# A change to a kernel

A Trainium2 kernel in raw Bass. Each change is traced through the code before it is run; then its result is given, and at the end why.

## The inputs

The reference program's inputs, by name, type and shape:

~~~text
x: float32 [16, 512, 128]
adj: float32 [16, 512, 512]
L0_gnn_eps: float32 [1]
L0_gnn_W1: float32 [128, 256]
L0_gnn_b1: float32 [256]
L0_gnn_W2: float32 [256, 128]
L0_gnn_b2: float32 [128]
L1_gnn_w_se: float32 [3, 128]
L1_gnn_b_se: float32 [3]
L1_gnn_conv1_w: float32 [128, 128, 1]
L1_gnn_bn1_g: float32 [128]
L1_gnn_bn1_b: float32 [128]
L1_gnn_bn1_m: float32 [128]
L1_gnn_bn1_v: float32 [128]
L1_gnn_conv2_w: float32 [128, 128, 17]
L1_gnn_bn2_g: float32 [128]
L1_gnn_bn2_b: float32 [128]
L1_gnn_bn2_m: float32 [128]
L1_gnn_bn2_v: float32 [128]
L1_gnn_w_msg: float32 [128, 128]
L1_gnn_b_msg: float32 [128]
L1_gnn_w_ih: float32 [384, 256]
L1_gnn_b_ih: float32 [384]
L1_gnn_w_hh: float32 [384, 128]
L1_gnn_b_hh: float32 [384]
L2_gnn_W: float32 [128, 128]
L2_gnn_a1: float32 [128]
L2_gnn_a2: float32 [128]
L2_gnn_g1: float32 [512]
L2_gnn_b1: float32 [512]
L2_gnn_g2: float32 [512]
L2_gnn_b2: float32 [512]
L2_gnn_g3: float32 [128]
L2_gnn_b3: float32 [128]
L3_gnn_W_w: float32 [128, 128]
L3_gnn_W_b: float32 [128]
L3_gnn_a_w: float32 [256]
L3_gnn_a_b: float32 [1]
~~~

## The kernel

This version passes the check below. Parts that the changes do not touch are left out, as marked.

~~~python
from contextlib import ExitStack
import numpy as np
import concourse.bass as bass
from concourse import mybir
P = 128
ALU = mybir.AluOpType
ACT = mybir.ActivationFunctionType
AX = mybir.AxisListType
F32 = mybir.dt.float32
F32R = mybir.dt.float32r
I32 = mybir.dt.int32
LN_EPS = 1e-5
# ... lines 13 to 21 left out
CI = {n: i for i, n in enumerate(COLS)}
ROWS = ["b2", "b_msg", "W_b"]
RI = {n: i for i, n in enumerate(ROWS)}
class Steps:
    def __init__(self, eng, sem, b, per_batch):
        self.eng, self.sem, self.base, self.per, self.k = eng, sem, b * per_batch, per_batch, 0
    def did(self, ins):
        ins.then_inc(self.sem, 1)
# ... lines 30 to 61 left out
def norm_shift(pool, st, t, zero):
# ... lines 63 to 65 left out
    st.did(pool.tensor_tensor(t.h[:, :], zero[:, :], t.a[:, :], ALU.subtract))
# ... lines 67 to 71 left out
def build(nc, x_tok, x_fm, adj_t, w1, w2, cols, rows, scal, masks, w_se, conv1, conv2, w_msg, w_ih, w_hh,
          l2_w, l2_wt, l3_w, l3_wt, ident_in, out):
    B, N, D = x_tok.shape
    C = N // P
# ... lines 76 to 79 left out
    M = N // 2
    L = M + PAD
    with ExitStack() as ctx:
        def sb(name, shape, dt=F32):
            return ctx.enter_context(nc.sbuf_tensor(name, shape, dt))
        def sem(name):
            return ctx.enter_context(nc.semaphore(name))
        x2_dram = nc.dram_tensor("x2_dram", (B, P, N), F32).ap()
        wh_dram = nc.dram_tensor("wh_dram", (B, P, C * D), F32).ap()
        hp_dram = nc.dram_tensor("hp_dram", (B, P, N), F32).ap()
# ... lines 90 to 94 left out
        bank = [*low, wide[:, 0, :], wide[:, 1, :], psum("bank7", [P, 512])]
        def tok(t):
            return t[:, :].rearrange("p (c d) -> p c d", c=C)
# ... lines 98 to 100 left out
        with ExitStack() as tmp:
# ... lines 102 to 106 left out
            w2s = tmp.enter_context(nc.sbuf_tensor("w2s", [P, 2, D], F32))
            wmsg = tmp.enter_context(nc.sbuf_tensor("wmsg", [P, D], F32))
# ... lines 109 to 120 left out
        PTs = [sb(f"PT{i}", [P, N]) for i in range(C)]
        ebc = [sb(f"ebc{i}", [P, N]) for i in range(2)]
# ... lines 123 to 129 left out
        tt1 = sb("tt1", [P, B, C])
# ... lines 131 to 143 left out
        ident = sb("ident", [P, P])
# ... lines 145 to 162 left out
        zero = sb("zero", [P, 1])
        gate = sb("gate", [P, 1])
        msg = sb("msg", [P, C, D])
        AT = sb("AT", [P, C, N])
        trT = sb("trT", [P, N])
        tzT = sb("tzT", [P, N])
# ... lines 169 to 173 left out
        whk = sb("whk", [P, C, D])
# ... lines 175 to 177 left out
        l3m = sb("l3m", [P, D + 1])
        v34c = sb("v34c", [P, 2])
        def norm_tiles(name):
            return NormTiles(bn=sb(name + "_bn", [P, C, 6]), mv=sb(name + "_mv", [P, C, 2]),
                             v=sb(name + "_v", [P, C]), y=sb(name + "_y", [P, C]),
                             h=sb(name + "_h", [P, C]), a=sb(name + "_a", [P, C]))
        na = norm_tiles("na")
        nb = norm_tiles("nb")
        lv = sb("lv", [P, C])
        lr = sb("lr", [P, C])
        lt = sb("lt", [P, C])
        mb = sb("mb", [P, B])
        mtot = sb("mtot", [P, 1])
        vare = sb("vare", [P, 1])
        mbc = sb("mbc", [P, B])
        mj = sb("mj", [P, C])
        vj = sb("vj", [P, C])
        s1 = sb("s1", [P, C])
        s1k = sb("s1k", [P, 2, C])
        st2 = st2_
        mv2 = sb("mv2", [P, C, 2])
        c2 = sb("c2", [P, C])
        d2 = sb("d2", [P, C])
        mv3 = sb("mv3", [P, 2])
        a3 = sb("a3", [P, 2])
        nmax = sb("nmax", [P, C])
        rsum = sb("rsum", [P, C])
        vu = sb("vu", [P, C])
# ... lines 206 to 219 stand in the diff
        s_adj = sem("s_adj")
        s_adj2 = sem("s_adj2")
        s_w2 = sem("s_w2")
        s_w3 = sem("s_w3")
        s_split = sem("s_split")
        s_x = sem("s_x")
        s_pre = sem("s_pre")
        s_prep = sem("s_prep")
        s_half = sem("s_half")
        s_agg = sem("s_agg")
        s_h0 = sem("s_h0")
        s_hid = sem("s_hid")
        s_hidr = sem("s_hidr")
        s_y = sem("s_y")
        s_xb = sem("s_xb")
        s_ysb = sem("s_ysb")
        s_ln1 = sem("s_ln1")
        s_st = {n: sem(f"s_stat{n}") for n in (1, 2)}
        s_rt = {n: sem(f"s_root{n}") for n in (1, 2)}
        s_x1t = sem("s_x1t")
        s_x1T = sem("s_x1T")
        s_s = sem("s_s")
        s_srow = sem("s_srow")
        s_slr = sem("s_slr")
        s_nsq = sem("s_nsq")
        s_nsqc = sem("s_nsqc")
        s_c1 = sem("s_c1")
        s_c1T = sem("s_c1T")
# ... lines 248 to 251 left out
        s_xnl = sem("s_xnl")
        s_msg = sem("s_msg")
        s_msgb = sem("s_msgb")
        s_msgr = sem("s_msgr")
        s_dist = sem("s_dist")
        s_exp = sem("s_exp")
        s_A = sem("s_A")
        s_cv = sem("s_cv")
        s_cvx = sem("s_cvx")
        s_xc = sem("s_xc")
        s_nmp = sem("s_nmp")
        s_xn = sem("s_xn")
        s_gate = sem("s_gate")
        s_gh = sem("s_gh")
        s_tr = sem("s_tr")
        s_tz = sem("s_tz")
        s_gru = sem("s_gru")
        s_n = sem("s_n")
        s_tv = sem("s_tv")
        s_ln2 = sem("s_ln2")
        s_x2t = sem("s_x2t")
        s_x2T = sem("s_x2T")
        s_wh = sem("s_wh")
        s_whk = sem("s_whk")
        s_ec = sem("s_ec")
        s_x2st = sem("s_x2st")
        s_whst = sem("s_whst")
# ... lines 279 to 285 stand in the diff
        PA = [yk[:].rearrange("p c d -> p (c d)"), x2k[:].rearrange("p c d -> p (c d)"), x1T[:, 0, :], x1T[:, 1, :]]
        block = ctx.enter_context(nc.Block())
        N_WLOAD = 13
        PRE_STEPS = 6 + 3 + RSQRT_STEPS + 4
        GATES = 4
        S_STEPS = 7
        def iterations(eng, iteration):
            iteration(0, 0, True, False)
            with eng.Fori(0, (B - 2) // 2) as i:
                iteration(i * 2 + 1, 1, False, False)
                iteration(i * 2 + 2, 0, False, False)
            iteration(B - 1, 1, False, True)
        s_ET = sem("s_ET")
        s_ETc = sem("s_ETc")
        s_eist = sem("s_eist")
        s_mbp = sem("s_mbp")
        s_ps = sem("s_ps")
        s_vp = sem("s_vp")
        s_lB = sem("s_lB")
        s_bB = sem("s_bB")
        s_eb = sem("s_eb")
        s_ml = sem("s_ml")
        s_mC = sem("s_mC")
        s_st2 = sem("s_st2")
        s_ebcC = sem("s_ebcC")
# ... lines 311 to 325 stand in the diff
        s_st3 = sem("s_st3")
        s_fold = sem("s_fold")
        s_l3p = sem("s_l3p")
        s_l3m = sem("s_l3m")
        s_hl = [sem(f"s_hl{i}") for i in range(2)]
        s_xl = [sem(f"s_xl{i}") for i in range(2)]
        s_elu = sem("s_elu")
        s_sum = sem("s_sum")
        s_y3f = sem("s_y3f")
        s_y3t = sem("s_y3t")
        s_ef = sem("s_ef")
        s_bs3 = sem("s_bs3")
        s_mv3 = sem("s_mv3")
        s_v3 = sem("s_v3")
        s_rt3 = sem("s_rt3")
        s_q = sem("s_q")
        s_efx = sem("s_efx")
        s_rf = sem("s_rf")
        s_g = sem("s_g")
        s_num = sem("s_num")
        s_numc = sem("s_numc")
        s_wd = sem("s_wd")
        s_wr = sem("s_wr")
        s_hw = sem("s_hw")
        s_y4 = sem("s_y4")
        s_bs4 = sem("s_bs4")
        s_mv4 = sem("s_mv4")
# ... lines 353 to 362 left out
        expo = [x2T, ebc[0][:, :]]
        y3T = [AT[:, i, :] for i in (0, 1)]
        gB = [tok(AT[:, i, :]) for i in (2, 3)]
        numT = [zT[:, i, :] for i in (0, 1)]
        y4 = [tok(zT[:, i, :]) for i in (2, 3)]
        hw = tok(PTs[0])
        outk = [outk_[:, :, :], tok(PTs[3])]
# ... lines 370 to 378 left out
        mv3k, var3, root3, rF, nb3, q3 = carve(PTs[1], (2 * B * C, B * C, B * C, B * C, B * C, 2 * B * C))
        mv4k, var4, root4, a4, nb4, eE = carve(PTs[2], (2 * B * C, B * C, B * C, B * C, B * C, B * C))
        fw, bn3, bn4 = carve(tzT, (3 * B * C, 2 * C * 6, 2 * C * 6))
# ... lines 382 to 409 left out
        def _(sp):
# ... lines 411 to 417 left out
            for dst, src in ((col[:], cols), (sc[:, :], scal.rearrange("(a r) -> a r", a=1).broadcast_to((P, 2))),
                             (raw(0, 2 * D), w1), (l2w[:], l2_w), (l3w[:], l3_w), (ident[:], ident_in),
                             (w2s[:], w2.rearrange("(h p) d -> p h d", p=P)),
                             (row[:, :, :], rows.rearrange("(a r) d -> a r d", a=1).broadcast_to((P, len(ROWS), D))),
# ... lines 422 to 434 left out
            def store_wh(b):
                sp.wait_ge(s_whk, 2 * (b + 1))
                sp.dma_start(wh_dram[b], whk[:].rearrange("p c d -> p (c d)")).then_inc(s_whst, 16)
            def sp_iteration(t, p, first, last):
                if not last:
                    sp.wait_ge(s_ysb, t + 1)
                    load_x(t + 1)
                if first:
                    sp.wait_ge(s_split, N_SPLIT)
                if not first:
                    if not last:
                        sp.wait_ge(s_adj, 16 * (t + 1))
                        load_adj(t + 1)
                    store_x2(t - 1)
                    store_wh(t - 1)
            iterations(sp, sp_iteration)
            store_x2(B - 1)
            store_wh(B - 1)
            sp.wait_ge(s_ETc, 1)
            sp.dma_start(ei_dram.rearrange("b a (c p) -> (b a c) p", p=P), ET[:]).then_inc(s_eist, 16)
            sp.wait_ge(s_eist, 16)
            sp.wait_ge(s_whst, 16 * B)
            sp.wait_ge(s_x2st, 16 * B)
            def load_ebc(b, p, s):
                sp.dma_start(ebc[p][:], ei_dram[b].broadcast_to((P, N))).then_inc(s, 16)
            load_ebc(0, 0, s_ebcC)
            sp.dma_start(whk[:].rearrange("p c d -> p (c d)"), wh_dram[0]).then_inc(s_whl, 16)
            sp.wait_ge(s_gate, GATES * B)
            with sp.Fori(0, WSLOTS) as i:
# ... lines 464 to 484 stand in the diff
                    sp.wait_ge(s_elu, 2 * (b - 1))
                sp.dma_start(hT[b % 2], hp_dram[b]).then_inc(s_hl[b % 2], 16)
            def load_x2(b):
# ... lines 488 to 500 stand in the diff
            def slot(s, has):
                if has(s + 5) and s + 5 > 1:
                    load_h(s + 5)
                    load_x2(s + 5)
                if has(s - 2):
                    store_out(s - 2)
            last_layer(slot)
            for p in range(2):
                sp.wait_ge(s_out[p], 16 * (B // 2))
        @block.gpsimd
        def _(pool):
            pool.wait_ge(s_w, 16 * N_WLOAD)
            pool.wait_ge(s_pre, PRE_STEPS)
            def make_xb(b):
                pool.wait_ge(s_x, 32 * (b + 1))
                pool.wait_ge(s_agg, b + 1)
                pool.tensor_tensor(xk[:], xk[:], row[:, RI["b2"]:RI["b2"] + 1, :].broadcast_to((P, C, D)),
                                   ALU.add).then_inc(s_xb, 1)
            def x1_low(b, p):
                pool.wait_ge(s_x1T, 2 * (b + 1))
                pool.tensor_tensor(x1p[p][1][:], x1T[:, p, :], x1p[p][0][:].bitcast(F32),
                                   ALU.subtract).then_inc(s_x1l, 1)
            def c1_low(b):
                pool.wait_ge(s_c1T, 4 * b + 1)
                even, odd, later = c1_phases()
                pool.tensor_tensor(c1d[:, 0, 0:L], even, odd, ALU.subtract).then_inc(s_c1l, 1)
                pool.tensor_tensor(c1d[:, 1, 0:L - 1], later, odd[:, 0:L - 1], ALU.subtract).then_inc(s_c1l, 1)
                for k, (whole, n) in enumerate(((c1d[:, 0, :], L), (c1d[:, 1, :], L - 1), (odd, L))):
# ... lines 529 to 531 left out
            def relu_msg(b):
                pool.wait_ge(s_msgb, b + 1)
                pool.tensor_tensor(gate[:], zero[:], zero[:], ALU.add)
                pool.tensor_scalar(msg[:], msg[:], 0.0, None, ALU.max).then_inc(s_msgr, 1)
            def root(n, b, tiles):
                pool.wait_ge(s_st[n], STAT_STEPS * (b + 1))
                st = Steps(pool, s_rt[n], b, ROOT_STEPS)
                norm_root(pool, st, tiles, power)
                st.end()
            def iteration(t, p, first, last):
                c1_low(t)
                if not first:
                    root(2, t - 1, nb)
                relu_msg(t)
                if not last:
                    make_xb(t + 1)
                    root(1, t + 1, na)
                    x1_low(t + 1, 1 - p)
            make_xb(0)
            root(1, 0, na)
            x1_low(0, 0)
            iterations(pool, iteration)
            root(2, B - 1, nb)
            pool.wait_ge(s_nmp, B)
            last_col = ident[:, P - 1:P].broadcast_to((P, P))
            pool.tensor_tensor(fold, ident[:], last_col, ALU.subtract).then_inc(s_fold, 1)
            pool.tensor_tensor(pick, ident[:], last_col, ALU.mult).then_inc(s_fold, 1)
            pool.wait_ge(s_st2, 1)
            def scores(t):
                for i, c in enumerate(TURNS):
# ... lines 562 to 580 stand in the diff
                pool.tensor_tensor(posi[b % 2], posi[b % 2], x2f[b % 2], ALU.add).then_inc(s_sum, 1)
            def root_3(b):
                pool.wait_ge(s_v3, b + 1)
                pool.tensor_tensor(root3[:, b, :], var3[:, b, :], power[:, :], ALU.pow).then_inc(s_rt3, 1)
            def norm_4(b):
                pool.wait_ge(s_v4, b + 1)
                pool.tensor_tensor(root4[:, b, :], var4[:, b, :], power[:, :], ALU.pow).then_inc(s_rt4, 1)
                pool.wait_ge(s_rt4, 3 * b + 1)
                pool.tensor_tensor(a4[:, b, :], mv4k[:, b, :, 0], root4[:, b, :], ALU.mult).then_inc(s_rt4, 1)
                pool.wait_ge(s_rt4, 3 * b + 2)
                pool.tensor_tensor(nb4[:, b, :], zero4[:, :], a4[:, b, :], ALU.subtract).then_inc(s_rt4, 1)
                pool.wait_ge(s_rt4, 3 * b + 3)
                if b > 1:
                    pool.wait_ge(s_out[b % 2], 16 * (b // 2))
                for c in range(C):
                    pool.tensor_scalar(outk[b % 2][:, c, :], y4[b % 2][:, c, :], root4[:, b, c:c + 1],
                                       nb4[:, b, c:c + 1], ALU.mult, ALU.add).then_inc(s_n4, 1)
            def slot(s, has):
                if has(s + 1):
                    root_3(s + 1)
                if has(s + 3):
                    layer_sum(s + 3)
                if has(s - 2):
                    norm_4(s - 2)
            last_layer(slot)
        @block.scalar
        def _(act):
            act.wait_ge(s_w, 16 * N_WLOAD)
            act.wait_ge(s_pre, PRE_STEPS)
            def hidden(b):
                for h in range(2):
                    act.wait_ge(s_hid, 2 * b + h + 1)
                    if not (isinstance(b, int) and b == 0):
# ... lines 614 to 616 left out
            def x1_t(b, p, old):
# ... lines 618 to 620 left out
                act.copy(x1p[p][0][:], bank[3][:]).then_inc(s_x1T, 1)
                act.copy(x1T[:, p, :], bank[3][:]).then_inc(s_x1T, 1)
            def x2_t(b):
                act.wait_ge(s_x2t, b + 1)
                if not (isinstance(b, int) and b == 0):
                    act.wait_ge(s_wh, b)
                act.copy(x2T, bank[5][:]).then_inc(s_x2T, 1)
            def iteration(t, p, first, last):
# ... lines 629 to 637 left out
                for k in range(2):
                    act.wait_ge(s_c1l, 5 * t + k + 1)
                    act.copy(c1p[0][:, k, 0:L - k], c1d[:, k, 0:L - k]).then_inc(s_c1T, 1)
                act.wait_ge(s_c1T, 4 * t + 1)
                act.copy(c1p[0][:, 2, :], c1_phases()[1]).then_inc(s_c1T, 1)
# ... lines 643 to 647 left out
                if not last:
# ... lines 649 to 657 left out
                act.copy(xnp_[0][:], bank[2][:]).then_inc(s_xn, 1)
                if not last:
# ... lines 660 to 669 left out
                act.activation(tzT[:], bank[5][:], ACT.Tanh, bias=half_b[:, 1:2], scale=0.5).then_inc(s_tz, 1)
# ... lines 671 to 675 left out
            hidden(0)
            x1_t(0, 0, False)
            iterations(act, iteration)
            x2_t(B - 1)
            act.wait_ge(s_ET, 1)
            act.copy(ET[:], bank[0][0:B * C, 0:P]).then_inc(s_ETc, 1)
            act.wait_ge(s_l3p, 2)
            act.copy(l3m[:, 0:D], bank[3][:, 0:D]).then_inc(s_l3m, 1)
            act.copy(l3m[:, D:], ident[:, P - 1:P]).then_inc(s_l3m, 1)
            for k in range(2):
                act.activation(v34c[:, k:k + 1], bank[6][:, k:k + 1], ACT.Identity, bias=v34[:, k:k + 1],
                               scale=-1.0 / D).then_inc(s_l3m, 1)
            def normed(b, p, c, s):
                act.activation(LT[:, c, :], ebc[p][:], ACT.Identity, bias=tt1[:, b, c:c + 1],
                               scale=s1[:, c:c + 1]).then_inc(s, 1)
            act.wait_ge(s_ps, STAT1)
            def leaky_parts(b, p, c, relu, s):
                for k, (dst, f) in enumerate(((LT[:, c, :], ACT.Identity), (relu, ACT.Relu))):
                    act.activation(dst, ebc[p][:], f, bias=tt1k[:, k, b, c:c + 1],
                                   scale=s1k[:, k, c:c + 1]).then_inc(s, 1)
            def stats_tiles(b):
                act.wait_ge(s_eb, b + 1)
                for c in range(C):
                    if b > 1:
                        act.wait_ge(s_bB, C * (b - 2) + c + 1)
                    act.activation((LT, zT)[b % 2][:, c, :], bank[EB[b % 2]][:], ACT.Relu, bias=tt1[:, b, c:c + 1],
                                   scale=s1[:, c:c + 1]).then_inc(s_lB, 1)
            for b in range(B):
# ... lines 704 to 743 stand in the diff
                act.wait_ge(s_hl[b % 2], 16 * (b // 2 + 1))
                if b > 1:
                    act.wait_ge(s_y3f, b - 1)
                act.activation(posi[b % 2], hT[b % 2], ACT.Relu, bias=a3[:, 1:2], scale=a3[:, 0:1]).then_inc(s_elu, 1)
            def negative(b):
                act.activation(expo[b % 2], hT[b % 2], ACT.Exp, bias=a3[:, 1:2], scale=a3[:, 0:1]).then_inc(s_elu, 1)
            def head_e(b):
                act.wait_ge(s_q, b + 1)
                if b > 1:
                    act.wait_ge(s_num, b - 1)
                act.activation(eE[:, b, :], q3[:, b, 0, :], ACT.Exp, bias=ec[:, 0:1]).then_inc(s_efx, 1)
                act.activation(gB[b % 2][:, :, D - 1], q3[:, b, 1, :], ACT.Exp, bias=ec[:, 1:2]).then_inc(s_efx, 1)
            def weigh(b):
                act.wait_ge(s_rf, 2 * (b + 1))
                for c in range(C):
                    act.activation(gB[b % 2][:, c, 0:D - 1], bank[Y3[b % 4]][:, c * D:(c + 1) * D - 1], ACT.Identity,
                                   bias=nb3[:, b, c:c + 1], scale=rF[:, b, c:c + 1]).then_inc(s_g, 1)
            def keep_num(b):
                act.wait_ge(s_num, b + 1)
                if b > 1:
                    act.wait_ge(s_wd, b - 1)
                act.copy(numT[b % 2], bank[3][:]).then_inc(s_numc, 1)
            def divide(b):
                act.wait_ge(s_wr, 3 * (b + 1))
                if b > 0:
                    act.wait_ge(s_y4, C * b)
                for c in range(C):
                    act.activation(hw[:, c, :], weighed(c)[:, 0:D], ACT.Copy, scale=fw[:, b, 2, c:c + 1]).then_inc(s_hw, 1)
# ... lines 772 to 786 left out
        def _(dve):
            pre = Steps(dve, s_pre, 0, PRE_STEPS)
            pre.did(dve.memset(ones[:], 1.0))
            pre.did(dve.memset(zero[:], 0.0))
# ... lines 791 to 826 left out
            def make_h0(b):
                dve.wait_ge(s_agg, b + 1)
                if not (isinstance(b, int) and b == 0):
                    dve.wait_ge(s_c1l, 5 * b)
                dve.wait_ge(s_x, 32 * (b + 1))
                if not (isinstance(b, int) and b == 0):
# ... lines 833 to 839 left out
            def make_x1(b):
                dve.wait_ge(s_y, b + 1)
                dve.wait_ge(s_xb, b + 1)
                if not (isinstance(b, int) and b == 0):
                    dve.wait_ge(s_x1t, b)
                dve.tensor_tensor(yk[:], tok(bank[6]), xk[:], ALU.add).then_inc(s_ysb, 1)
# ... lines 846 to 850 left out
            def make_x2(b):
                dve.wait_ge(s_tv, b + 1)
                norm_stats(dve, Steps(dve, s_st[2], b, STAT_STEPS), tok(bank[5]), nb)
            def finish_x2(b):
                dve.wait_ge(s_rt[2], ROOT_STEPS * (b + 1))
                if not (isinstance(b, int) and b == 0):
                    dve.wait_ge(s_x2t, b)
                norm_apply(dve, s_ln2, x2k, tok(bank[5]), nb)
            def keep_wh(b):
                dve.wait_ge(s_wh, b + 1)
                if not (isinstance(b, int) and b == 0):
                    dve.wait_ge(s_whst, 16 * b)
                for c0, c1, src in ((0, C - 1, bank[7][:, 0:(C - 1) * (D + 2)]), (C - 1, C, bank[1][:, 0:D + 2])):
                    src = src.rearrange("p (c k) -> p c k", k=D + 2)
                    dve.tensor_copy(whk[:, c0:c1, :], src[:, :, 0:D]).then_inc(s_whk, 1)
                    dve.tensor_copy(E12[:, b, c0:c1], src[:, :, D:]).then_inc(s_ec, 1)
            def iteration(t, p, first, last):
# ... lines 868 to 890 left out
                dve.tensor_tensor(msg[:], tok(bank[3]), row[:, RI["b_msg"]:RI["b_msg"] + 1, :].broadcast_to((P, C, D)),
                                  ALU.add).then_inc(s_msgb, 1)
                if not last:
# ... lines 894 to 904 left out
                if not last:
# ... lines 906 to 910 left out
                dve.scalar_tensor_tensor(out=by_parity(xcT[:]), scalar=bnsc[:, 1:2], in1=by_parity(xcT[:]),
                                         in0=bank[1][:, M:].rearrange("p (a m) -> p a m", a=1).broadcast_to((P, 2, M)),
# ... lines 913 to 917 left out
                if not last:
# ... lines 919 to 934 left out
                st.did(dve.scalar_tensor_tensor(out=ghT[:], in0=tzT[:], scalar=1.0, in1=ghT[:],
# ... lines 936 to 979 left out
            st.did(dve.tensor_tensor(dj[:], ejT[:], mj[:].rearrange("p (c a) -> p c a", a=1).broadcast_to((P, C, B)),
                                     ALU.subtract))
            st.wait()
            st.did(dve.scalar_tensor_tensor(out=djq[:], in0=mbc[:].rearrange("p (a b) -> p a b", a=1).broadcast_to((P, C, B)),
# ... lines 984 to 995 left out
            st.did(dve.tensor_tensor(s1[:], lr[:], col[:, CI["g1_0"]:CI["g1_0"] + C], ALU.mult))
            st.did(dve.tensor_scalar(t1[:], dj[:], mtot[:, 0:1], None, ALU.subtract))
            st.wait()
            st.did(dve.tensor_tensor(t1[:], t1[:], s1[:].rearrange("p (c a) -> p c a", a=1).broadcast_to((P, C, B)),
                                     ALU.mult))
            st.wait()
            st.did(dve.tensor_tensor(tt1[:], t1[:].rearrange("p c b -> p b c"),
                                     col[:, CI["be1_0"]:CI["be1_0"] + C].rearrange("p (a c) -> p a c", a=1)
                                     .broadcast_to((P, B, C)), ALU.add))
            st.wait()
            for k, part in enumerate((SLOPE, 1 - SLOPE)):
                st.did(dve.tensor_scalar(s1k[:, k, :], s1[:], part, None, ALU.mult))
                st.did(dve.tensor_scalar(tt1k[:, k], tt1[:], part, None, ALU.mult))
            st.end()
            def count_batch(b):
                for c in range(C):
                    dve.wait_ge(s_lB, C * b + c + 1)
                    dve.bn_stats(st2[:, c, b, :], (LT, zT)[b % 2][:, c, :]).then_inc(s_bB, 1)
# ... lines 1014 to 1018 left out
            for c in range(C):
                s2.did(dve.bn_aggr(mv2[:, c, :], st2[:, c, :, :].rearrange("p b s -> p (b s)")))
            s2.did(dve.tensor_tensor(vu[:], s1[:], s1[:], ALU.mult))
            s2.wait()
            s2.did(dve.tensor_tensor(vu[:], vu[:], vj[:], ALU.mult))
            s2.did(dve.tensor_tensor(mn[:], mv2[:, :, 0], be1, ALU.subtract))
            s2.wait()
            s2.did(dve.tensor_scalar(vl[:], vu[:], SLOPE * SLOPE, None, ALU.mult))
            s2.did(dve.scalar_tensor_tensor(out=mn[:], in0=mn[:], scalar=2 * SLOPE * (1 - SLOPE), in1=mv2[:, :, 0],
                                            op0=ALU.mult, op1=ALU.mult))
            s2.wait()
            s2.did(dve.scalar_tensor_tensor(out=vl[:], in0=mv2[:, :, 1], scalar=1 - SLOPE * SLOPE, in1=vl[:],
                                            op0=ALU.mult, op1=ALU.add))
            s2.did(dve.tensor_scalar(ml[:], mv2[:, :, 0], 1 - SLOPE, None, ALU.mult))
            s2.wait()
            s2.did(dve.tensor_tensor(vl[:], vl[:], mn[:], ALU.add))
            s2.wait()
            rsqrt(dve, s2, lv[:], lr[:], lt[:], vl[:], LN_EPS)
            dve.scalar_tensor_tensor(out=ml[:], in0=be1, scalar=SLOPE, in1=ml[:], op0=ALU.mult,
                                     op1=ALU.add).then_inc(s_ml, 1)
            s2.did(dve.tensor_tensor(c2[:], lr[:], col[:, CI["g2_0"]:CI["g2_0"] + C], ALU.mult))
            s2.wait()
            dve.wait_ge(s_ml, 1)
            s2.did(dve.tensor_tensor(d2[:], c2[:], ml[:], ALU.mult))
            s2.wait()
            dve.tensor_tensor(d2[:], col[:, CI["be2_0"]:CI["be2_0"] + C], d2[:], ALU.subtract).then_inc(s_st2, 1)
            s2.end()
            def leaky(c, done):
# ... lines 1047 to 1092 stand in the diff
            s3.did(dve.bn_aggr(mv3[:], st3[:, :, :].rearrange("p b s -> p (b s)")))
            s3.wait()
            rsqrt(dve, s3, lv[:, 0:1], lr[:, 0:1], lt[:, 0:1], mv3[:, 1:2], LN_EPS)
            s3.did(dve.tensor_tensor(a3[:, 0:1], lr[:, 0:1], col[:, CI["g3"]:CI["g3"] + 1], ALU.mult))
            s3.wait()
            s3.did(dve.tensor_tensor(lt[:, 0:1], a3[:, 0:1], mv3[:, 0:1], ALU.mult))
            s3.wait()
            s3.did(dve.tensor_tensor(a3[:, 1:2], col[:, CI["b3"]:CI["b3"] + 1], lt[:, 0:1], ALU.subtract))
            s3.end()
            def layer_out(b):
                dve.wait_ge(s_sum, b + 1)
                dve.wait_ge(s_elu, 2 * (b + 1))
                if b > 1:
                    dve.wait_ge(s_ef, b - 1)
                dve.scalar_tensor_tensor(out=y3T[b % 2], in0=expo[b % 2], scalar=1.0, in1=posi[b % 2],
                                         op0=ALU.min, op1=ALU.add).then_inc(s_y3f, 1)
            def stats_3(b):
                dve.wait_ge(s_y3t, b + 1)
                for c in range(C):
                    dve.bn_stats(bn3[:, b % 2, c, :], tok(bank[Y3[b % 4]])[:, c, :]).then_inc(s_bs3, 1)
                for c in range(C):
                    dve.wait_ge(s_bs3, C * b + c + 1)
                    dve.bn_aggr(mv3k[:, b, c, :], bn3[:, b % 2, c, :]).then_inc(s_mv3, 1)
                dve.wait_ge(s_mv3, C * (b + 1))
                dve.tensor_scalar(var3[:, b, :], mv3k[:, b, :, 1], LN_EPS, None, ALU.add).then_inc(s_v3, 1)
            def scores_3(b):
                dve.wait_ge(s_rt3, b + 1)
                dve.wait_ge(s_ef, b + 1)
                dve.tensor_tensor(q3[:, b].rearrange("p k c -> p c k"),
                                  bank[7][:, 0:2 * C].rearrange("p (c k) -> p c k", k=2),
                                  root3[:, b, :].rearrange("p (c a) -> p c a", a=1).broadcast_to((P, C, 2)),
# ... lines 1124 to 1130 left out
            def weights(b):
# ... lines 1132 to 1136 left out
                dve.reciprocal(fw[:, b, 1, :], fw[:, b, 0, :]).then_inc(s_wr, 1)
                dve.wait_ge(s_wr, 3 * b + 2)
                dve.tensor_tensor(fw[:, b, 2, :], fw[:, b, 1, :], eE[:, b, :], ALU.mult).then_inc(s_wr, 1)
            def sum_4(b):
                if b > 1:
                    dve.wait_ge(s_n4, C * (b - 1))
                for c in range(C):
                    dve.wait_ge(s_hw, C * b + c + 1)
                    dve.scalar_tensor_tensor(out=y4[b % 2][:, c, :], in0=tok(bank[Y3[b % 4]])[:, c, :],
# ... lines 1146 to 1173 left out
        def _(pe):
            def mm(out_, w, x, start, stop):
                return pe.matmul(out_, w, x, start=start, stop=stop)
# ... lines 1177 to 1180 left out
            def turn4(dst, src):
                for c in range(C):
                    ins = pe.transpose(dst[:, c * P:(c + 1) * P], src[:, c * P:(c + 1) * P], ident[:])
                return ins
            def flat(t):
                return t[:].rearrange("p c d -> p (c d)")
            def aggregate(b):
                pe.wait_ge(s_adj, 16 * (b + 1))
                pe.wait_ge(s_x, 32 * (b + 1))
                for c in range(C):
                    ins = mm(bank[4][:], xk[:, c, :], adj[:, adj_slot(b), c, :], c == 0, c == C - 1)
                ins.then_inc(s_agg, 1)
# ... lines 1193 to 1196 left out
            mm(bank[7][:, 0:2], l2w[:], col[:, CI["a1"]:CI["a1"] + 2], True, True)
            mm(bank[7][:, 2:4], l3w[:], a34, True, True)
            mm(bank[7][:, 4:6], AT[:, 0, 0:P], a34, True, True).then_inc(s_prep, 1)
            pe.wait_ge(s_pre, PRE_STEPS)
            pe.wait_ge(s_half, 4)
            def hid(b):
                pe.wait_ge(s_h0p, 2 * (b + 1))
                if not (isinstance(b, int) and b == 0):
# ... lines 1205 to 1208 left out
            def y_rows(b):
                pe.wait_ge(s_hidr, 2 * (b + 1))
                if not (isinstance(b, int) and b == 0):
                    pe.wait_ge(s_exp, C * (b - 1) + 2)
                for c in range(C):
                    for h in range(2):
                        ins = mm(bank[6][:, c * D:(c + 1) * D], hidT[:, h, c * P:(c + 1) * P], w2s[:, h, :],
                                 h == 0, h == 1)
                ins.then_inc(s_y, 1)
            def turn_x1(b):
                pe.wait_ge(s_ln1, C * (b + 1))
                turn4(bank[3], flat(yk)).then_inc(s_x1t, 1)
            def turn_v(b):
                pe.wait_ge(s_gru, 6 * (b + 1))
                turn4(bank[5], vT).then_inc(s_tv, 1)
            def turn_x2(b):
                pe.wait_ge(s_ln2, C * (b + 1))
                turn4(bank[5], flat(x2k)).then_inc(s_x2t, 1)
            def third_in(b):
                pe.wait_ge(s_x2T, b + 1)
                if isinstance(b, int) and b == B - 1:
# ... lines 1230 to 1232 left out
                for c in range(C):
                    ins = mm(wh_psum(c), x2T[:, c * P:(c + 1) * P], l2wt[:], True, True)
                ins.then_inc(s_wh, 1)
            def iteration(t, p, first, last):
# ... lines 1237 to 1239 left out
                mm(bank[1][SE, :], wse[:], xT1, True, True).then_inc(s_s, 1)
                for c in range(C):
                    ins = mm(bank[3][:, c * D:(c + 1) * D], xT1[:, c * P:(c + 1) * P], wmsg[:], True, True)
                ins.then_inc(s_msg, 1)
# ... lines 1244 to 1247 left out
                if not last:
# ... lines 1249 to 1255 left out
                def conv(part, k0, k1):
# ... lines 1257 to 1259 left out
                    for k in range(k0, min(k1, len(taps))):
                        ins = mm3(dst, [w[:, taps[k], :] for w in conv2p], [x[:, part, k:k + M] for x in c1p],
                                  k == 0, k == len(taps) - 1)
                    return ins
# ... lines 1264 to 1268 left out
                for c in range(C):
                    mm(bank[DIST[c]][:], Lt[0:64, c * P:(c + 1) * P], Rt[0:64, :], True, True).then_inc(s_dist, 1)
# ... lines 1271 to 1273 left out
                if not last:
                    hid(t + 1)
                conv(2, 4, 7)
                if not last:
# ... lines 1278 to 1285 left out
                for c in range(C):
                    ins = mm(bank[2][:], msg[:, c, :], AT[:, c, :], c == 0, c == C - 1)
                ins.then_inc(s_nmp, 1)
# ... lines 1289 to 1294 left out
                if not last:
# ... lines 1296 to 1302 left out
                if not last:
# ... lines 1304 to 1316 left out
            turn_v(B - 1)
            turn_x2(B - 1)
            third_in(B - 1)
            pe.wait_ge(s_ps, 2)
            mm(bank[1][:, 0:B * C], ones[:], e1[:], True, True).then_inc(s_mbp, 1)
            pe.transpose(bank[0][0:B * C, 0:P], e1[:], ident[:]).then_inc(s_ET, 1)
            pe.wait_ge(s_ps, 9)
            mm(bank[2][:, 0:B * C], ones[:], e1c[:], True, True).then_inc(s_vp, 1)
            pe.wait_ge(s_fold, 2)
            mm(bank[3][:, 0:D], fold, l3wt[:], True, False)
            mm(bank[3][:, 0:D], pick, row[:, RI["W_b"], :], False, True).then_inc(s_l3p, 1)
            mm(bank[6][:, 0:2], ones[:], v34[:], True, True).then_inc(s_l3p, 1)
            for b in range(B):
                if b > 1:
                    pe.wait_ge(s_lB, C * (b - 1))
                for c in range(C):
                    of_chunk = e1[:, b * C + c:b * C + c + 1].broadcast_to((P, P))
                    ins = mm(bank[EB[b % 2]][:, c * P:(c + 1) * P], of_chunk, ident[:], True, True)
                ins.then_inc(s_eb, 1)
            def third_turn(t, first):
                if not first:
                    pe.wait_ge(s_ex, C * t)
                for i, k in enumerate(TURNS):
                    pe.wait_ge(s_z, C * t + i + 1)
                    for c in range(C):
                        ins = pe.transpose(bank[c][:, k * P:(k + 1) * P], zT[:, k, c * P:(c + 1) * P], ident[:])
                        if i == C - 1:
# ... lines 1344 to 1375 stand in the diff
                if b > 3:
                    pe.wait_ge(s_y4, C * (b - 3))
                turn4(bank[Y3[b % 4]], y3T[b % 2]).then_inc(s_y3t, 1)
                if b > 0:
                    pe.wait_ge(s_q, b)
                for c in range(C):
                    ins = mm(bank[7][:, 2 * c:2 * c + 2], y3T[b % 2][:, c * P:(c + 1) * P], v34c[:], True, True)
                ins.then_inc(s_ef, 1)
            def tail_num(b):
                if b > 0:
                    pe.wait_ge(s_numc, b)
                for c in range(C):
                    pe.wait_ge(s_g, C * b + c + 1)
                    ins = mm(bank[3][:], gB[b % 2][:, c, :], adj[:, b, c, :], c == 0, c == C - 1)
                ins.then_inc(s_num, 1)
            def tail_weigh(b):
                pe.wait_ge(s_numc, b + 1)
                if b > 0:
                    pe.wait_ge(s_hw, C * b)
                for c in range(C):
                    ins = mm(weighed(c), numT[b % 2][:, c * P:(c + 1) * P], l3m[:], True, True)
                ins.then_inc(s_wd, 1)
            def slot(s, has):
                if has(s):
                    tail_num(s)
                if has(s + 2):
                    head_turn(s + 2)
# ... lines 1403 to 1418 left out
def kernel(**inputs):
# ... lines 1420 to 1429 left out
    B, N, D = a["x"].shape
# ... lines 1431 to 1434 left out
    for i, v in enumerate(parts(a["L0_gnn_b1"], 2)):
# ... lines 1436 to 1442 left out
    for new, old in (("g1", "g1"), ("be1", "b1"), ("g2", "g2"), ("be2", "b2")):
        for i, v in enumerate(parts(a[f"L2_gnn_{old}"], N // P)):
# ... lines 1445 to 1465 left out
~~~

## The check

Each version is built for the chip and then run in the instruction-level simulator with its race detector on. The run must end, and the outputs must be finite and agree with the reference within bounds. A version can fail by a data race, a semaphore race, a deadlock, NaN or inf, wrong values, a read of memory that it has not written, or a refusal by the build. The simulator fills memory that was never written with NaN and refuses most reads of bytes that still belong to an earlier tile. The race detector takes semaphore waits and drains, with what follows from them, as order. Queue order serves between TensorE's matmuls and transposes, except in the row-tile case below; on another engine it does not order a compute instruction's write after an earlier compute instruction's read, whatever the distance. It also counts as data races, when nothing orders them, two engines on one PSUM bank and 32-partition quadrant, reads included; two matmuls from different row tiles of one tiling mode into one bank and quadrant; and two Pool instructions in which different Q7 cores both read or both write the same 16 partitions, the cores being counted from each operand's start partition. A wait on an engine's compute instruction covers its earlier compute instructions. Most reads of SBUF or PSUM bytes last written under another tensor's name are refused, padding included.

## Change 1, to the kernel above

~~~diff
--- before.py
+++ after.py
@@ -206,14 +206,14 @@
         mn = sb("mn", [P, C])
         ml = sb("ml", [P, C])
         vl = sb("vl", [P, C])
-        rrec = sb("rrec", [P, C])
+        rrec = sb("rrec", [P, 2, C])
         h0T = x2T
         c1d = hidT[:, :, 0:L]
         xcT = trT
         vT = ghT
         LT = AT
         hpT = nT
-        diag = tzT
+        hk = tok(tzT)
         LR = hidT
         SE = slice(64, P)
         s_w = sem("s_w")
@@ -279,7 +279,7 @@
         DIST = [1, 6, 7, 2]
         STAT3 = 1 + RSQRT_STEPS + 3
         STAT1 = 22 + RSQRT_STEPS + 4
-        LB = 2 + 2 * 2
+        LC = 1 + 2 * 2
         TURNS = (2, 3, 0, 1)
         PB = [4, 5, 6, 4]
         EB = [4, 5]
@@ -311,15 +311,17 @@
         s_whl = sem("s_whl")
         s_lC = sem("s_lC")
         s_aC = sem("s_aC")
+        s_u0 = sem("s_u0")
         s_z = sem("s_z")
         s_zt = sem("s_zt")
         s_mx = sem("s_mx")
         s_ex = sem("s_ex")
         s_rr = sem("s_rr")
-        s_dg = sem("s_dg")
+        s_hk = sem("s_hk")
         s_pt = sem("s_pt")
         s_pa = sem("s_pa")
         s_hp = sem("s_hp")
+        s_hpT = sem("s_hpT")
         s_hpe = sem("s_hpe")
         s_hps = sem("s_hps")
         s_hpst = sem("s_hpst")
@@ -464,21 +466,13 @@
                 sp.dma_start(adj[:, i], adj_t[i].rearrange("(c p) i -> p c i", p=P)).then_inc(s_adj2, 16)
             sp.wait_ge(s_ebcC, 16)
             load_ebc(1, 1, s_ebcC)
-            def load_ebc_again(b, p):
-                sp.wait_ge(s_lC, LB * (b - 1))
-                sp.wait_ge(s_ebcC, 16 * b)
-                load_ebc(b, p, s_ebcC)
-            load_ebc_again(2, 0)
-            def third(t, p, more):
-                if more > 1:
-                    load_ebc_again(t + 3, 1 - p)
-                sp.wait_ge(s_hpe, t + 1)
-                sp.dma_start(hp_dram[t], hpT[:]).then_inc(s_hpst, 16)
-                if more > 0:
-                    sp.dma_start(whk[:].rearrange("p c d -> p (c d)"), wh_dram[t + 1]).then_inc(s_whl, 16)
-            with sp.Fori(0, (B - 4) // 2) as i:
-                third(i * 2, 0, 2)
-                third(i * 2 + 1, 1, 2)
+            def load_ebc_again(b):
+                sp.wait_ge(s_lC, LC * (b - 1))
+                sp.wait_ge(s_u0, b - 1)
+                load_ebc(b, b % 2, s_ebcC)
+            def store_hp(b):
+                sp.wait_ge(s_hpe, b + 1)
+                sp.dma_start(hp_dram[b], hpT[:]).then_inc(s_hpst, 16)
             def load_h(b):
                 sp.wait_ge(s_hpst, 16 * (b + 1))
                 if b > 1:
@@ -488,13 +482,19 @@
                 if b > 1:
                     sp.wait_ge(s_sum, b - 1)
                 sp.dma_start(x2f[b % 2], x2_dram[b]).then_inc(s_xl[b % 2], 16)
+            for t in range(B):
+                if t + 2 < B:
+                    load_ebc_again(t + 2)
+                if t > 1:
+                    store_hp(t - 2)
+                if t + 1 < B:
+                    sp.wait_ge(s_hp, t + 1)
+                    sp.dma_start(whk[:].rearrange("p c d -> p (c d)"), wh_dram[t + 1]).then_inc(s_whl, 16)
             for b in range(2):
                 load_h(b)
                 load_x2(b)
-            third(B - 4, 0, 2)
-            third(B - 3, 1, 1)
-            third(B - 2, 0, 1)
-            third(B - 1, 1, 0)
+            for b in range(B - 2, B):
+                store_hp(b)
             def store_out(b):
                 sp.wait_ge(s_n4, C * (b + 1))
                 sp.dma_start(out[b].rearrange("(c p) d -> p c d", p=P), outk[b % 2]).then_inc(s_out[b % 2], 16)
@@ -562,19 +562,24 @@
                     if c < 2:
                         pool.wait_ge(s_mC, 2 * t + c + 1)
                     else:
-                        pool.wait_ge(s_lC, LB * t + 2 * (i + 1))
+                        pool.wait_ge(s_lC, LC * t + 2 * (i + 1))
                         pool.tensor_tensor(LT[:, c, :], LT[:, c, :], LR[:, c - 2, :], ALU.add).then_inc(s_aC, 1)
                         pool.wait_ge(s_aC, 2 * t + i + 1)
-                    if not isinstance(t, int):
+                    if t > 0:
                         pool.wait_ge(s_zt, C * t)
-                    if i or not isinstance(t, int):
-                        pool.wait_ge(s_z, C * t + i)
-                    pool.tensor_tensor(gate[:], zero[:], zero[:], ALU.add)
                     pool.tensor_scalar(zT[:, c, :], LT[:, c, :], c2[:, c:c + 1], d2[:, c:c + 1],
                                        ALU.mult, ALU.add).then_inc(s_z, 1)
-            scores(0)
-            with pool.Fori(1, B) as t:
+            def first_chunk(b):
+                pool.wait_ge(s_ebcC, 16 * (b + 1))
+                if b > 0:
+                    pool.wait_ge(s_z, C * (b - 1) + 3)
+                pool.tensor_scalar(LT[:, 0, :], ebc[b % 2][:], s1[:, 0:1], tt1[:, b, 0:1],
+                                   ALU.mult, ALU.add).then_inc(s_u0, 1)
+            first_chunk(0)
+            for t in range(B):
                 scores(t)
+                if t + 1 < B:
+                    first_chunk(t + 1)
             def layer_sum(b):
                 pool.wait_ge(s_elu, 2 * b + 1)
                 pool.wait_ge(s_xl[b % 2], 16 * (b // 2 + 1))
@@ -704,40 +709,37 @@
                 stats_tiles(b)
             def normed_all(b, p):
                 act.wait_ge(s_ebcC, 16 * (b + 1))
-                for i, c in enumerate(TURNS):
-                    if not (isinstance(b, int) and b == 0):
+                for i, c in ((0, 2), (1, 3), (3, 1)):
+                    if b > 0:
                         act.wait_ge(s_z, C * (b - 1) + i + 1)
                     if c < 2:
                         normed(b, p, c, s_lC)
                     else:
                         leaky_parts(b, p, c, LR[:, c - 2, :], s_lC)
             def product_out(t):
-                act.wait_ge(s_hp, t + 1)
+                act.wait_ge(s_hpT, t + 1)
                 if not (isinstance(t, int) and t == 0):
                     act.wait_ge(s_hpst, 16 * t)
                     act.wait_ge(s_hps, t)
-                act.copy(hpT[:], bank[7][:]).then_inc(s_hpe, 1)
-            def third(t, p, first, last):
+                act.copy(hpT[:], bank[6][:]).then_inc(s_hpe, 1)
+            def third(t):
                 for c in range(C):
                     act.wait_ge(s_mx, C * t + c + 1)
-                    if not first:
+                    if t > 0:
                         act.wait_ge(s_pt, C * t)
+                        act.wait_ge(s_rr, t)
                     act.activation(PTs[c][:], bank[c][:], ACT.Exp, bias=nmax[:, c:c + 1],
                                    accum_out=rsum[:, c:c + 1]).then_inc(s_ex, 1)
-                if not first:
-                    product_out(t - 1)
-                if not last:
-                    normed_all(t + 2, p)
+                if t > 1:
+                    product_out(t - 2)
+                if t + 2 < B:
+                    normed_all(t + 2, t % 2)
             act.wait_ge(s_bB, C * B)
             normed_all(0, 0)
             normed_all(1, 1)
-            third(0, 0, True, False)
-            third(1, 1, False, False)
-            with act.Fori(0, (B - 4) // 2) as i:
-                third(i * 2 + 2, 0, False, False)
-                third(i * 2 + 3, 1, False, False)
-            third(B - 2, 0, False, True)
-            third(B - 1, 1, False, True)
+            for t in range(B):
+                third(t)
+            product_out(B - 2)
             product_out(B - 1)
             act.wait_ge(s_st3, STAT3)
             def positive(b):
@@ -1047,46 +1049,54 @@
                 dve.scalar_tensor_tensor(out=LT[:, c, :], in0=LT[:, c, :], scalar=SLOPE, in1=LT[:, c, :],
                                          op0=ALU.mult, op1=ALU.max).then_inc(done, 1)
             def third_leaky(t, c):
-                dve.wait_ge(s_lC, LB * t + 5 + c)
+                if c == 0:
+                    dve.wait_ge(s_u0, t + 1)
+                else:
+                    dve.wait_ge(s_lC, LC * t + 5)
                 leaky(c, s_mC)
             def row_max(t, c, first):
                 dve.wait_ge(s_zt, C * t + c + 1)
                 if not first:
                     dve.wait_ge(s_ex, C * t)
                 dve.tensor_reduce(nmax[:, c:c + 1], bank[c][:], AX.X, ALU.max, negate=True).then_inc(s_mx, 1)
-            def row_diag(t, c):
-                dve.wait_ge(s_ex, C * t + c + 1)
-                dve.reciprocal(rrec[:, c:c + 1], rsum[:, c:c + 1]).then_inc(s_rr, 1)
-                dve.wait_ge(s_rr, C * t + c + 1)
-                dve.tensor_scalar(diag[:, c * P:(c + 1) * P], ident[:], rrec[:, c:c + 1], None,
-                                  ALU.mult).then_inc(s_dg, 1)
+            def row_scale(t):
+                dve.wait_ge(s_ex, C * (t + 1))
+                dve.reciprocal(rrec[:, t % 2, :], rsum[:, :]).then_inc(s_rr, 1)
+            def product_scaled(t):
+                dve.wait_ge(s_hp, t + 1)
+                dve.wait_ge(s_rr, t + 1)
+                if t > 0:
+                    dve.wait_ge(s_hpT, t)
+                dve.tensor_tensor(hk, tok(bank[7]), rrec[:, t % 2, :].rearrange("p (c a) -> p c a", a=1).broadcast_to((P, C, D)),
+                                  ALU.mult).then_inc(s_hk, 1)
             def masked(t, c):
                 dve.wait_ge(s_pt, C * t + c + 1)
                 dve.tensor_tensor(PA[c], bank[PB[c]][:], adj[:, t, c, :], ALU.mult).then_inc(s_pa, 1)
             def third_stats(t):
                 dve.wait_ge(s_hpe, t + 1)
                 dve.bn_stats(st3[:, t, :], hpT[:]).then_inc(s_hps, 1)
-            def third(t, first, last):
-                for c in range(C):
-                    row_max(t, c, first)
-                for c in range(C):
-                    row_diag(t, c)
-                if not last:
+            def third(t):
+                for c in range(C):
+                    row_max(t, c, t == 0)
+                if t > 0:
+                    product_scaled(t - 1)
+                if t + 1 < B:
                     for c in range(2):
                         third_leaky(t + 1, c)
                 masked(t, 0)
                 masked(t, 1)
-                if not first:
-                    third_stats(t - 1)
+                row_scale(t)
+                if t > 1:
+                    third_stats(t - 2)
                 masked(t, 2)
                 masked(t, 3)
             dve.wait_ge(s_adj2, 16 * WSLOTS)
             for c in range(2):
                 third_leaky(0, c)
-            third(0, True, False)
-            with dve.Fori(1, B - 1) as t:
-                third(t, False, False)
-            third(B - 1, False, True)
+            for t in range(B):
+                third(t)
+            product_scaled(B - 1)
+            third_stats(B - 2)
             third_stats(B - 1)
             s3 = Steps(dve, s_st3, 0, STAT3)
             dve.wait_ge(s_hps, B)
@@ -1344,32 +1354,39 @@
                             ins.then_inc(s_zt, 1)
             def third_turn_back(t):
                 for c in range(C):
+                    if c == 2 and t > 1:
+                        pe.wait_ge(s_hpe, t - 1)
                     if c == 3:
                         pe.wait_ge(s_pa, C * t + 1)
                     for k in range(C):
                         if c == 0:
-                            pe.wait_ge(s_dg, C * t + k + 1)
-                        ins = mm(bank[PB[c]][:, k * P:(k + 1) * P], PTs[k][:, c * P:(c + 1) * P],
-                                 diag[:, k * P:(k + 1) * P], True, True)
+                            pe.wait_ge(s_ex, C * t + k + 1)
+                        ins = pe.transpose(bank[PB[c]][:, k * P:(k + 1) * P], PTs[k][:, c * P:(c + 1) * P], ident[:])
                     ins.then_inc(s_pt, 1)
-            def third_product(t, first):
+            def third_product(t):
                 pe.wait_ge(s_whl, 16 * (t + 1))
-                if not first:
+                if t > 0:
+                    pe.wait_ge(s_hk, t)
+                pe.wait_ge(s_pa, C * (t + 1))
+                for k in range(C):
+                    for c in range(C):
+                        ins = mm(bank[7][:, k * P:(k + 1) * P], PA[c][:, k * P:(k + 1) * P], whk[:, c, :],
+                                 c == 0, c == C - 1)
+                ins.then_inc(s_hp, 1)
+            def turn_hp(t):
+                pe.wait_ge(s_hk, t + 1)
+                if t > 0:
                     pe.wait_ge(s_hpe, t)
-                for c in range(C):
-                    pe.wait_ge(s_pa, C * t + c + 1)
-                    ins = mm(bank[7][:], whk[:, c, :], PA[c], c == 0, c == C - 1)
-                ins.then_inc(s_hp, 1)
+                turn4(bank[6], hk.rearrange("p c d -> p (c d)")).then_inc(s_hpT, 1)
             third_turn(0, True)
-            third_turn_back(0)
-            third_turn(1, False)
-            third_product(0, True)
-            with pe.Fori(1, B - 1) as t:
+            for t in range(B):
                 third_turn_back(t)
-                third_turn(t + 1, False)
-                third_product(t, False)
-            third_turn_back(B - 1)
-            third_product(B - 1, False)
+                if t + 1 < B:
+                    third_turn(t + 1, False)
+                third_product(t)
+                if t > 0:
+                    turn_hp(t - 1)
+            turn_hp(B - 1)
             pe.wait_ge(s_l3m, 4)
             def head_turn(b):
                 pe.wait_ge(s_y3f, b + 1)
~~~

### Trace

1. The diff in order.
- `rrec` grows from `[P, C]` to `[P, 2, C]`. `diag` goes and `hk = tok(tzT)` comes.
- `LB` = 6 becomes `LC` = 5. New semaphores are `s_u0`, `s_hk` and `s_hpT`; `s_dg` goes.
- SP: `load_ebc_again`, `store_hp` and the whk loads are rearranged into one unrolled loop.
- Pool: `scores` loses its `s_z` wait and the `gate` instruction. `first_chunk` writes LT chunk 0 from `ebc`.
- ACT: `normed_all` does chunks 2, 3, 1. `product_out` reads bank 6 and lags two batches.
- DVE: `row_scale` and `product_scaled` replace `row_diag`.
- PE: transposes replace the diag matmuls, the product is token-major in bank 7, and `turn_hp` writes bank 6.

2. Space and operands. `rrec` adds 16 bytes per partition. `pe.transpose` takes fp32 `PTs` and `ident`, as `turn4` does. Pool reads only SBUF (`ebc`, `s1`, `tt1`). `product_scaled` has one PSUM input, bank 7, and one SBUF input. All are legal.

3. Does `LC` count right? Chunks 2 and 3 give two increments each from `leaky_parts`, and chunk 1 gives one: 5. Pool waits for 5t+2 and 5t+4, and DVE chunk 1 waits for 5t+5. The counts agree.

4. Is LT chunk 0 safe? `first_chunk(b)` waits `s_z` 4(b-1)+3. TURNS puts chunk 0 third, so its read is finished. DVE chunk 0 waits `s_u0` t+1, and Pool then waits `s_mC` 2t+1. Chunk 1 is rewritten by ACT after `s_z` 4(b-1)+4. For b = 0, Pool has passed `s_st2`, hence the statistics reads. Closed.

5. Does dropping Pool's `s_z` wait and the `gate` instruction expose anything? Successive score instructions write different zT chunks, and each chunk's input add is covered by `s_aC` 2t+i+1. Overwriting zT waits `s_zt` 4t. The operands start on one partition, so cores keep their own rows. Closed.

6. PSUM bank 6 has two users, `turn_back` c=2 and `turn_hp`.
- At t=2, c=2 waits `s_hpe` 1, which is `product_out(0)`, the reader of `turn_hp(0)`.
- `turn_hp(t-1)` follows `third_product(t)`, which waits `s_pa` 4(t+1), so `masked(t, 2)` has read the bank. `turn_hp(t)` also waits `s_hpe` t.
- Bank 4's second use, c=3, waits `s_pa` 4t+1.
Ordered on each trip.

7. `rrec`, `rsum` and `hk`.
- `row_scale(t)` reads `rsum` after `s_ex` 4(t+1), and ACT rewrites it only after `s_rr` t.
- Slot t%2 was last read by `product_scaled(t-2)`. `product_scaled(t-1)`, earlier on DVE than `row_scale(t)`, waits `s_hpT` t-1, and that transpose waited `s_hk` t-1. The write follows the read.
- `hk` is rewritten after `s_hpT` t. Bank 7 is rewritten after `s_hk` t.

8. whk and hpT. The whk load t+1 waits `s_hp` t+1, after the last read. `product_out(t)` waits `s_hpst` 16t and `s_hps` t. Stores therefore follow one another through `s_hpe`, and `s_hpst` has one increment source outstanding at a time.

9. Could it deadlock? Middle trip t=3.
- PE `turn_back(3)` needs `product_out(1)`, placed in ACT `third(3)` after the exps. That needs `turn_hp(1)` from PE trip 2, store 0 and `third_stats(0)` from DVE trip 2.
- ACT's `normed_all(5)` needs the load that SP issues in its trip 3, after `s_hp` 3, which is product 2 on PE trip 2.
At the end, `product_out(B-2)`, `product_out(B-1)` and SP's last two stores match. No cycle shows.

10. `s_ebcC`, the semaphore of the ebc loads. The old `load_ebc_again` had two waits, `sp.wait_ge(s_lC, LB * (b - 1))` and `sp.wait_ge(s_ebcC, 16 * b)`. The new one has `sp.wait_ge(s_lC, LC * (b - 1))` and `sp.wait_ge(s_u0, b - 1)`. The second old wait, which held load b until loads 0 to b-1 had landed, is gone. Do the new waits imply it?

11. Run for b=2. SP waits `s_ebcC` 16, issues load 1 into `ebc[1]`, and enters trip t=0, `load_ebc_again(2)`: `s_lC` 5 and `s_u0` 1.
- `s_lC` reaches 5 at the end of `normed_all(0)`, which waited only for `s_ebcC` 16.
- `s_u0` reaches 1 at `first_chunk(0)`, which also waited only for 16.
Neither depends on load 1. Nothing printed on SP between the two loads waits for it.

12. Load 2 into `ebc[0]` can therefore be in flight with load 1, both adding 16 to `s_ebcC`. `normed_all(1)` waits `act.wait_ge(s_ebcC, 16 * (b + 1))` = 32, as does Pool's `first_chunk(1)`. From 16, the value 32 can be met by load 1's increments, load 2's, or a mixture. The Trainium skill's DMA page says DMAs from one queue are not ordered in completion and that two in flight sharing one semaphore can satisfy a wait before the first has landed.

13. Does a later trip order them? For b=3, SP waits `s_hp` 1 in the previous trip, then `s_lC` 10 and `s_u0` 2. Product 0 needs scores of batches 0 and 1, and `s_lC` 10 is `normed_all(1)`, which needed 32. Load 2 is needed by `normed_all(2)`, not by any of these. The gap recurs, but b=2 comes first.

14. Does the overlap also touch data? The two loads write different ebc buffers, and load 2's overwrite of `ebc[0]` is covered by `s_lC` 5 and `s_u0` 1. The fault lies in the semaphore: a wait for 32 with two unordered sources. An early pass would let ACT or Pool read `ebc[1]` before load 1 lands, a consequence of the same fault.

15. Weighing. The other new accesses close. The missing `s_ebcC` order holds on every schedule, since no wait separates loads 1 and 2, and it is met at the first trip of the last phase. The forecast is a semaphore race on `s_ebcC`; a data race on `ebc[1]` from the same cause ranks second.

Verdict before the run: it fails with a semaphore race (chance of passing: 7 in 100).

### Result

The version failed with a semaphore race.

~~~text
SemaphoreRace: SP (I-205) increments semaphore 174:s_ebcC from 32 to 48 and is not ordered after Activation (I-1569)'s wait for it >= 32, which can be met by SP (I-202) (incremented it to 32) and also by this update: on hardware the wait may pass after either.
~~~

## Trying a fix

Steps 10 to 12 found this: SP (I-202) is load 1, 16 to 32; SP (I-205) is load 2, 32 to 48; Activation (I-1569) is the wait for 32 in `normed_all(1, 1)`. The repair restores the dropped wait for earlier loads.

~~~diff
--- before.py
+++ after.py
@@ -470,4 +470,5 @@
                 sp.wait_ge(s_lC, LC * (b - 1))
                 sp.wait_ge(s_u0, b - 1)
+                sp.wait_ge(s_ebcC, 16 * b)
                 load_ebc(b, b % 2, s_ebcC)
             def store_hp(b):
~~~

Load b now follows the increments of loads 0 to b-1, so the waits for 32, and for each later count, on ACT and Pool can be met only by the loads they count. The added wait needs only loads already issued, so it closes no cycle, and no count or tile changes. The whk, hp and x2 loads keep their own orders. The remaining risk is a fault in the rearranged phase that this race hid. Chance of passing: 89 in 100.

The patched version passed the check.

The pass confirms that this wait removes the race and that the rearranged phase ends with correct values in the simulator; the patched version was not run on a chip. The patch cures the fault with the one wait that `load_ebc_again` had lost, and the rest of the change stands. It gives up the overlap of one `ebc` load with the next. A semaphore per `ebc` buffer might keep that overlap, but no run tested it.

## Why change 1 failed

The rule that decides the case: for a wait for at least a count, an increment that it did not count is safe when ordered after that wait, or after the increments that the wait counted. Here it was ordered after neither. Before the change, `sp.wait_ge(s_ebcC, 16 * b)` supplied the second order. By the DMA page named in step 12, stale reads were observed on trn2 in one test program whose DMAs in flight shared a semaphore; here ACT or Pool could read stale `ebc[1]`.

The trace in hindsight. The forecast was right. Steps 10 to 12 decided it and hold: they name the removed wait, run b = 2 and reach the wait for 32. Step 13's recurrence recounts: load 3 needs `s_hp` 1, `s_lC` 10 and `s_u0` 2, none of which needs load 2. Step 15 is wrong in two details: the waits for `s_lC` 5 and `s_u0` 1 do stand between loads 1 and 2, though neither needs load 1, and the phase is not the last, since `last_layer(slot)` follows it.

The second fault of step 15, a data race on `ebc[1]`, shares the cause; the patched version does not have it, since ACT and Pool now pass their wait for 32 only after load 1 has landed. Its pass also supports, for the simulator, what steps 3 to 9 closed.

To carry over. When a change rewrites the function that issues repeated DMA loads on one shared semaphore, list the waits it had and check that each load's increment is still ordered after each earlier wait that does not count it, or after the increments which that wait counts. Here the waits on the consumers of an older load gave neither order.
